# A change to a kernel

A Trainium2 kernel in raw Bass. Each change is traced through the code before it is run; then its result is given, and at the end why.

## The inputs

The reference program's inputs, by name, type and shape:

~~~text
L0_attn_x: float32 [4, 2048, 256]
L0_attn_Wq: float32 [256, 256]
L0_attn_Wk: float32 [256, 256]
L0_attn_Wv: float32 [256, 256]
L0_attn_Wo: float32 [256, 256]
L0_attn_bo: float32 [256]
L0_ffn_w1: float32 [8, 256, 128]
L0_ffn_b1: float32 [8, 128]
L0_ffn_w2: float32 [8, 128, 256]
L0_ffn_b2: float32 [8, 256]
L0_ffn_centroids: float32 [8, 256]
L0_ffn_w_route: float32 [8, 256]
~~~

## The kernel

This version passes the check below. Parts that the changes do not touch are left out, as marked.

~~~python
from contextlib import ExitStack
import concourse.bass as bass
from concourse import mybir
F32 = mybir.dt.float32
BF16 = mybir.dt.bfloat16
F32R = mybir.dt.float32r
I32 = mybir.dt.int32
ALU = mybir.AluOpType
ACT = mybir.ActivationFunctionType
AX = mybir.AxisListType
P = 128
B, N, D = 4, 2048, 256
H, HD = 16, 16
E, F = 8, 128
CH = 512
NC = N // CH
NCH = B * NC
TT = CH // P
KD = D // P
# ... lines 20 to 25 left out
PRODUCTS = ((0, 0), (0, 1), (1, 0))
LEAD = 2
def done(n):
    return n + 1 + LEAD
def two_before(n):
    return n - 1 + LEAD
def wait_alone(eng, semaphore, value, passed):
    eng.wait_ge(semaphore, value)
    eng.sem_inc(passed, 1)
def layer_kernel(nc, x, wqkv, wo, bo, w1, b1, w2, b2, cent, wr, cos, sin, tri, ident, out):
    ctx = ExitStack()
    with ctx:
        def sb(name, shape, dt=F32):
            return ctx.enter_context(nc.sbuf_tensor(name, shape, dt))
        def sem(name):
            return ctx.enter_context(nc.semaphore(name))
# ... lines 42 to 44 left out
        bank = ctx.enter_context(nc.psum_tensor("bank", [P, 8, CH], F32))
        ident_sb = sb("ident_sb", [P, P])
# ... lines 47 to 53 left out
def load_const(nc, ctx, sb, sem, ident, ident_sb):
    loaded = sem("ident_loaded")
    with nc.Block() as block:
        @block.sync
        def _(sp):
            sp.dma_start(ident_sb[:], ident).then_inc(loaded, 16)
            sp.wait_ge(loaded, 16)
def project(nc, ctx, x, wqkv, cos, sin, ident_sb, bank, parts_dram, v_dram):
    def sb(name, shape, dt=F32):
        return ctx.enter_context(nc.sbuf_tensor(name, shape, dt))
    def sem(name):
        return ctx.enter_context(nc.semaphore(name))
    NT = 2 * KD
    w_in = sb("a_w_in", [P, KD, 3 * D])
    w = [sb(f"a_w{i}", [P, KD, 3 * D], F32R) for i in range(2)]
    cos_sb = sb("cos_sb", [P, N])
    sin_sb = sb("sin_sb", [P, N])
    x_sb = [sb(f"a_x{u}", [P, TT, D]) for u in range(2)]
    xn = [sb(f"a_xn{u}", [P, TT, D]) for u in range(2)]
    xnT = [[sb(f"a_xnT{u}{i}", [P, KD, CH], F32R) for i in range(2)] for u in range(2)]
    stats = sb("a_stats", [P, TT, 6])
# ... lines 75 to 80 stand in the diff
    rot = [sb(f"a_rot{u}", [P, NT, CH]) for u in range(2)]
    rest = sb("a_rest", [P, NT, CH])
    parts = [sb(f"a_parts{u}", [P, 3, NT, CH], BF16) for u in range(2)]
    v_sb = [sb(f"a_v{u}", [P, TT, H, 2 * HD]) for u in range(2)]
    passed = sem("a_passed")
    weights_loaded = sem("a_weights_loaded")
    x_loaded = [sem(f"a_x_loaded{u}") for u in range(2)]
    parts_stored = [sem(f"a_parts_stored{u}") for u in range(2)]
    v_stored = [sem(f"a_v_stored{u}") for u in range(2)]
    consts_set = sem("a_consts_set")
# ... lines 91 to 96 stand in the diff
    xnT_ready = sem("a_xnT_ready")
    w_high_ready = sem("a_w_high_ready")
    w_ready = sem("a_w_ready")
# ... lines 100 to 119 stand in the diff
    with nc.Block() as block:
        @block.sync
        def _(sp):
            def load_x(n, u):
                sp.dma_start(x_sb[u][:], x[bass.ds(n * CH, CH), :].rearrange("(t p) d -> p t d", p=P))\
                  .then_inc(x_loaded[u], 16)
            load_x(0, 0)
            sp.dma_start(w_in[:], wqkv.rearrange("(k p) n -> p k n", p=P)).then_inc(weights_loaded, 16)
# ... lines 128 to 136 stand in the diff
                for t in range(TT):
                    sp.dma_start(v_dram[bass.ds(b, 1), :, :, c * TT + t, :].rearrange("o p g r -> p (o g) r"),
                                 v_sb[u][:, t].rearrange("p (g j) r -> p g (j r)", g=NG)).then_inc(v_stored[u], 16)
                wait_alone(sp, part2_ready, done(n) * 2, passed)
                for i in range(3):
                    for q in range(2):
                        sp.dma_start(parts_dram[i, q, bass.ds(b, 1), :, c * CH:(c + 1) * CH]
                                     .rearrange("o (k p) t -> p (o k) t", p=P),
                                     parts[u][:, i, KD * q:KD * (q + 1)]).then_inc(parts_stored[u], 16)
            over_chunks(body)(sp)
            for u in range(2):
                sp.wait_ge(v_stored[u], 16 * TT * (NCH // 2 + 1))
                sp.wait_ge(parts_stored[u], 16 * 6 * (NCH // 2 + 1))
        @block.tensor
        def _(pe):
            def transposes(n, u):
                pe.wait_ge(xn_ready, done(n))
                pe.wait_ge(xnT_ready, done(n) - 1)
                for k in range(KD):
                    for t in range(TT):
                        mm = pe.transpose(bank[:, k, t * P:(t + 1) * P], xn[u][:, t, k * P:(k + 1) * P], ident_sb[:])
                mm.then_inc(xnT_summed, 1)
# ... lines 159 to 177 stand in the diff
                    for k in range(KD):
                        for i, (a, z) in enumerate(PRODUCTS):
                            mm = pe.matmul(bank[:, 6 + t // 2, (t % 2) * D:(t % 2 + 1) * D],
                                           xnT[u][a][:, k, t * P:(t + 1) * P], w[z][:, k, 2 * D:3 * D],
                                           start=(k + i == 0), stop=(k == KD - 1 and i == 2))
                mm.then_inc(v_summed, 1)
            over_chunks(body)(pe)
# ... lines 185 to 224 stand in the diff
        @block.gpsimd
# ... lines 226 to 231 stand in the diff
                pool.sem_inc(v_stored[u], 16 * TT)
            def rests(n, u, q):
                of = slice(KD * q, KD * (q + 1))
                pool.wait_ge(part0_ready, n * 2 + q + 1)
                nc.gpsimd.tensor_tensor(rest[:, of], rot[u][:, of], parts[u][:, 0, of],
                                        ALU.subtract).then_inc(rest_ready, 1)
            def last_part(n, u, q):
                of = slice(KD * q, KD * (q + 1))
# ... lines 240 to 260 stand in the diff
                ins.then_inc(ln_step, 1)
                wait_alone(dve, ln_step, n * LN_STEPS + 1, passed)
# ... lines 263 to 282 stand in the diff
                nc.vector.stream_shuffle(swapped[q][:], bank[:, 2 + KD * q:2 + KD * (q + 1), :],
# ... lines 284 to 304 stand in the diff
        return ctx.enter_context(nc.sbuf_tensor(name, shape, dt))
    def sem(name):
        return ctx.enter_context(nc.semaphore(name))
# ... lines 308 to 316 left out
    passed = sem("b_passed")
# ... lines 318 to 342 left out
            def load(b, g, u):
                for to, picked, q in ((q_sb, QPART, 0), (k_sb, KPART, 1)):
                    for r, part in enumerate(picked):
                        sp.dma_start(to[u][r * HD:(r + 1) * HD, :, :],
                                     parts_dram[part, q, bass.ds(b, 1), g * JH * HD:(g + 1) * JH * HD, :]
                                     .rearrange("o (j d) t -> d (o j) t", d=HD)).then_inc(qkv_loaded[u], 16)
                sp.dma_start(v_sb[u][:].rearrange("p k j r -> p (k j r)"),
                             v_dram[bass.ds(b, 1), :, g].rearrange("o p k r -> (o p) (k r)")).then_inc(qkv_loaded[u], 16)
# ... lines 351 to 455 left out
def experts(nc, ctx, x, wo, bo, w1, b1, w2, b2, cent, wr, ident_sb, bank, att_dram, out):
    def sb(name, shape, dt=F32):
        return ctx.enter_context(nc.sbuf_tensor(name, shape, dt))
    def sem(name):
        return ctx.enter_context(nc.semaphore(name))
    wo_in = sb("c_wo_in", [P, KD, D])
    w1_in = sb("c_w1_in", [P, KD, E, F])
    w2_in = sb("c_w2_in", [P, E, D])
    wo_sb = [sb(f"c_wo{i}", [P, KD, D], F32R) for i in range(2)]
    bo_sb = sb("c_bo", [P, TT, D])
    w1_sb = [sb(f"c_w1{i}", [P, KD, E, F], F32R) for i in range(2)]
    b1_sb = sb("c_b1", [P, E])
    w2_sb = [sb(f"c_w2{i}", [P, E, D], F32R) for i in range(2)]
    b2_sb = sb("c_b2", [E, D])
# ... lines 470 to 475 left out
    minus_half = sb("c_minus_half", [P, TT])
# ... lines 477 to 479 left out
    x_sb = [sb(f"c_x{u}", [P, TT, D]) for u in range(2)]
    x2 = [sb(f"c_x2{u}", [P, TT, D]) for u in range(2)]
    xn = [sb(f"c_xn{u}", [P, TT, D]) for u in range(2)]
    xnT32 = [sb(f"c_xnT32{u}", [P, KD, CH]) for u in range(2)]
    xnT = [[sb(f"c_xnT{u}{i}", [P, KD, CH], F32R) for i in range(2)] for u in range(2)]
    scoresT = sb("c_scoresT", [P, P])
    stats = sb("c_stats", [P, TT, 6])
    mv = sb("c_mv", [P, TT, 2])
    var_eps = sb("c_var_eps", [P, TT])
    rstd = sb("c_rstd", [P, TT])
    sq = sb("c_sq", [P, TT])
    root = sb("c_root", [P, TT])
    length = [sb(f"c_length{u}", [P, TT]) for u in range(2)]
# ... lines 493 to 499 left out
    gates = [sb(f"c_gates{u}", [P, TT, E]) for u in range(2)]
    gatesT = sb("c_gatesT", [E, CH])
    HB = 4
    hid32 = [sb(f"c_hid32{i}", [P, CH]) for i in range(HB)]
    hid = [sb(f"c_hid{i}", [P, E, CH], F32R) for i in range(2)]
    acc = [sb(f"c_acc{u}", [P, TT, D]) for u in range(2)]
    y = [sb(f"c_y{u}", [P, TT, D]) for u in range(2)]
    passed = sem("c_passed")
    weights_loaded = sem("c_weights_loaded")
    att_loaded = [sem(f"c_att_loaded{u}") for u in range(2)]
    out_stored = [sem(f"c_out_stored{u}") for u in range(2)]
    consts_set = sem("c_consts_set")
    cent_step = sem("c_cent_step")
    cent_rooted = sem("c_cent_rooted")
# ... lines 514 to 519 stand in the diff
    rstd_ready = sem("c_rstd_ready")
    xn_ready = sem("c_xn_ready")
    xnT_summed = sem("c_xnT_summed")
    xnT_high_ready = sem("c_xnT_high_ready")
    xnT_ready = sem("c_xnT_ready")
    weights_high = sem("c_weights_high")
    weights_ready = sem("c_weights_ready")
    att_high = sem("c_att_high")
    att_ready = sem("c_att_ready")
    scoresT_summed = sem("c_scoresT_summed")
    scoresT_ready = sem("c_scoresT_ready")
    hid32_ready = sem("c_hid32_ready")
    hid_high = sem("c_hid_high")
    scores_summed = sem("c_scores_summed")
    gate_step = sem("c_gate_step")
    exps_ready = sem("c_exps_ready")
    gates_ready = sem("c_gates_ready")
    gatesT_summed = sem("c_gatesT_summed")
    gatesT_ready = sem("c_gatesT_ready")
    hid_summed = sem("c_hid_summed")
    hid_ready = sem("c_hid_ready")
# ... lines 541 to 556 stand in the diff
            def load(n, u):
                sp.dma_start(att_sb[u][:], att_dram[bass.ds(n, 1)].rearrange("o (k p) t -> p (o k) t", p=P))\
                  .then_inc(att_loaded[u], 16)
                sp.dma_start(x_sb[u][:], x[bass.ds(n * CH, CH), :].rearrange("(t p) d -> p t d", p=P))\
                  .then_inc(att_loaded[u], 16)
            weights = [(cent_sb[:], cent), (wr_sb[:], wr), (wo_in[:], wo.rearrange("(k p) n -> p k n", p=P)),
                       (w1_in[:, 0], w1[:, 0:P, :].rearrange("e p f -> p e f")),
# ... lines 564 to 590 stand in the diff
                            mm = pe.matmul(bank[:, 2 + t // 2, (t % 2) * D:(t % 2 + 1) * D],
                                           att[u][a][:, k, t * P:(t + 1) * P], wo_sb[z][:, k, :],
                                           start=(k + i == 0), stop=(k == KD - 1 and i == 2))
                mm.then_inc(o_summed, 1)
            def turned(n, u):
                pe.wait_ge(xn_ready, done(n))
                pe.wait_ge(xnT_ready, done(n) - 1)
                for k in range(KD):
                    for t in range(TT):
                        mm = pe.transpose(bank[:, 4 + k, t * P:(t + 1) * P], xn[u][:, t, k * P:(k + 1) * P], ident_sb[:])
                mm.then_inc(xnT_summed, 1)
            def routed(n, u):
                pe.wait_ge(xnT_ready, done(n))
                for k in range(KD):
                    for t in range(TT):
                        mm = pe.matmul(bank[32 * t:32 * (t + 1), 2, 0:P], route[:, k, :],
                                       xnT32[u][:, k, t * P:(t + 1) * P], start=(k == 0), stop=(k == KD - 1))
                mm.then_inc(scoresT_summed, 1)
# ... lines 609 to 714 stand in the diff
            nc.gpsimd.memset(minus_half[:], -0.5).then_inc(consts_set, 1)
            nc.gpsimd.memset(half[:], 0.5).then_inc(consts_set, 1)
            pool.wait_ge(consts_set, 2)
            pool.wait_ge(cent_step, 2)
# ... lines 719 to 749 stand in the diff
            for u in range(2):
                dve.sem_inc(out_stored[u], 16)
            dve.wait_ge(weights_loaded, 16 * WEIGHTS)
# ... lines 753 to 758 stand in the diff
            nc.vector.reciprocal(cent_n[:], cent_s[:]).then_inc(cent_step, 1)
            dve.wait_ge(cent_step, 3)
            nc.vector.tensor_scalar(cent_sb[:], cent_sb[:], cent_n[:, 0:1], None, ALU.mult).then_inc(cent_step, 1)
            dve.wait_ge(routeT_summed, 1)
# ... lines 763 to 802 stand in the diff
                if stage == 4:
                    wait_alone(dve, gate_step, n * GATE_STAGES + stage, passed)
                elif stage > 0:
                    dve.wait_ge(gate_step, n * GATE_STAGES + stage)
                if stage == 0:
                    dve.wait_ge(xn_ready, done(n))
                    link(nc.vector.tensor_scalar(length[u][:], length[u][:], 1e-12, None, ALU.max))
                if stage == 1:
                    link(nc.vector.reciprocal(length[u][:], length[u][:]))
                if stage == 2:
# ... lines 813 to 836 left out
                if stage == 10:
                    nc.vector.tensor_tensor(gates[u][:], kept[:], total[:].unsqueeze(2).to_broadcast([P, TT, E]),
                                            ALU.mult).then_inc(gates_ready, 1)
            def add(n, i, u, m):
                e, a = m // 2, m % 2
                dve.wait_ge(y_summed, n * YB + m + 1)
                if m >= 2:
                    dve.wait_ge(y_added, n * YB + m - 1 + LEAD * YB)
                if e < E:
                    for t in (2 * a, 2 * a + 1):
                        ins = nc.vector.scalar_tensor_tensor(
                            out=acc[u][:, t], in0=bank[:, 6 + m % 2, (t % 2) * D:(t % 2 + 1) * D],
                            scalar=gates[u][:, t, e:e + 1], in1=(x2 if e == 0 else acc)[u][:, t],
                            op0=ALU.mult, op1=ALU.add)
                else:
                    if a == 0:
                        dve.wait_ge(out_stored[u], 16 * (i + 1))
                    ins = nc.vector.tensor_tensor(y[u][:, 2 * a:2 * a + 2],
# ... lines 855 to 874 stand in the diff
    import concourse.bacc as bacc
    from concourse.bass_utils import run_bass_kernel_spmd
# ... lines 877 to 899 left out
~~~

## The check

Each version is built for the chip and then run in the instruction-level simulator with its race detector on. The run must end, and the outputs must be finite and agree with the reference within bounds. A version can fail by a data race, a semaphore race, a deadlock, NaN or inf, wrong values, a read of memory that it has not written, or a refusal by the build. The simulator fills memory that was never written with NaN and refuses most reads of bytes that still belong to an earlier tile.

## Change 1, to the kernel above

~~~diff
--- before.py
+++ after.py
@@ -75,6 +75,7 @@
     mv = sb("a_mv", [P, TT, 2])
     std = sb("a_std", [P, TT, 1])
     rstd = sb("a_rstd", [P, TT, 1])
+    shift = sb("a_shift", [P, TT, 1])
     eps = sb("a_eps", [P, 1])
     cosed = [sb(f"a_cosed{q}", [P, KD, CH]) for q in range(2)]
     swapped = [sb(f"a_swapped{q}", [P, KD, CH]) for q in range(2)]
@@ -91,6 +92,8 @@
     ln_step = sem("a_ln_step")
     var_ready = sem("a_var_ready")
     std_ready = sem("a_std_ready")
+    shift_ready = sem("a_shift_ready")
+    halves_ready = sem("a_halves_ready")
     xn_ready = sem("a_xn_ready")
     xnT_summed = sem("a_xnT_summed")
     xnT_high_ready = sem("a_xnT_high_ready")
@@ -100,20 +103,21 @@
     qk_summed = sem("a_qk_summed")
     v_summed = sem("a_v_summed")
     v_ready = sem("a_v_ready")
+    q_step = sem("a_q_step")
     rope_step = sem("a_rope_step")
-    rot_ready = sem("a_rot_ready")
+    rot_ready = [sem("a_q_rot_ready"), sem("a_k_rot_ready")]
     part0_ready = sem("a_part0_ready")
     rest_ready = sem("a_rest_ready")
     part1_ready = sem("a_part1_ready")
     part2_ready = sem("a_part2_ready")
-    LN_STEPS, ROPE_STEPS = 2, 3 * 2
+    LN_STEPS, ROPE_STEPS = 2, 2 + 2
     def over_chunks(body):
         def run(eng):
             with eng.Fori(0, B - 1) as b:
                 for c in range(NC):
-                    body(eng, b, c, False)
+                    body(eng, b, c, NC)
             for c in range(NC):
-                body(eng, B - 1, c, c == NC - 1)
+                body(eng, B - 1, c, NC - 1 - c)
         return run
     def halves(b, c):
         return b * (NC // 2) + c // 2 + 1
@@ -128,9 +132,9 @@
             sp.dma_start(cos_sb[:], cos).then_inc(weights_loaded, 16)
             sp.dma_start(sin_sb[:], sin).then_inc(weights_loaded, 16)
             load_x(1, 1)
-            def body(sp, b, c, last):
+            def body(sp, b, c, ahead):
                 n, u = b * NC + c, c % 2
-                if not (isinstance(n, int) and n + 2 >= NCH):
+                if ahead >= 2:
                     wait_alone(sp, xn_ready, done(n), passed)
                     load_x(n + 2, u)
                 wait_alone(sp, v_ready, done(n), passed)
@@ -159,19 +163,21 @@
             pe.sem_inc(xnT_summed, LEAD)
             transposes(0, 0)
             pe.wait_ge(w_ready, 1)
-            def body(pe, b, c, last):
+            def body(pe, b, c, ahead):
                 n, u = b * NC + c, c % 2
                 pe.wait_ge(xnT_ready, done(n))
                 for t in range(NT):
-                    if t % KD == 0:
-                        pe.wait_ge(rot_ready, n * 2 + t // KD + 1)
+                    if t == 0:
+                        pe.wait_ge(rot_ready[0], n + 1)
+                    if t == KD:
+                        pe.wait_ge(halves_ready, n + 1)
                     for k in range(KD):
                         for i, (a, z) in enumerate(PRODUCTS):
                             mm = pe.matmul(bank[:, 2 + t, :], w[a][:, k, t * P:(t + 1) * P], xnT[u][z][:, k, :],
                                            start=(k + i == 0), stop=(k == KD - 1 and i == 2))
                     if t % KD == KD - 1:
                         mm.then_inc(qk_summed, 1)
-                if not last:
+                if ahead >= 1:
                     transposes(n + 1, 1 - u)
                 pe.wait_ge(v_ready, done(n) - 1)
                 for t in range(TT):
@@ -185,40 +191,52 @@
         @block.scalar
         def _(act):
             act.sem_inc(v_ready, LEAD)
+            act.sem_inc(xn_ready, LEAD)
             act.wait_ge(weights_loaded, 48)
             nc.scalar.copy(w[0][:], w_in[:]).then_inc(w_high_ready, 1)
             def spread(n):
                 act.wait_ge(var_ready, n + 1)
                 nc.scalar.activation(std[:], mv[:, :, 1:2], ACT.Sqrt, bias=eps[:, 0:1]).then_inc(std_ready, 1)
+            def normed(n, u):
+                act.wait_ge(shift_ready, n + 1)
+                act.wait_ge(xnT_summed, two_before(n))
+                for t in range(TT):
+                    ins = nc.scalar.activation(xn[u][:, t], x_sb[u][:, t], ACT.Identity, bias=shift[:, t],
+                                               scale=rstd[:, t])
+                ins.then_inc(xn_ready, 1)
             def turned(n, u):
                 act.wait_ge(xnT_summed, done(n))
                 nc.scalar.copy(xnT[u][0][:], bank[:, 0:KD, :]).then_inc(xnT_high_ready, 1)
             def part(i, n, u, q):
                 of = slice(KD * q, KD * (q + 1))
                 if i == 0:
-                    act.wait_ge(rot_ready, (n + 1) * 2 + q + 1)
+                    act.wait_ge(rot_ready[q], n + 2)
                     nc.scalar.copy(parts[u][:, 0, of], rot[u][:, of]).then_inc(part0_ready, 1)
                 else:
                     act.wait_ge(rest_ready, n * 2 + q + 1)
                     nc.scalar.copy(parts[u][:, 1, of], rest[:, of]).then_inc(part1_ready, 1)
             act.wait_ge(consts_set, 3)
             spread(0)
+            normed(0, 0)
+            spread(1)
             turned(0, 0)
-            def body(act, b, c, last):
+            def body(act, b, c, ahead):
                 n, u = b * NC + c, c % 2
-                if not last:
-                    spread(n + 1)
+                if ahead >= 1:
+                    normed(n + 1, 1 - u)
                 act.wait_ge(parts_stored[u], 16 * 6 * halves(b, c))
                 part(0, n, u, 0)
-                if not last:
+                if ahead >= 1:
                     turned(n + 1, 1 - u)
+                if ahead >= 2:
+                    spread(n + 2)
+                part(1, n, u, 0)
                 act.wait_ge(v_summed, n + 1)
                 act.wait_ge(v_stored[u], 16 * TT * halves(b, c))
                 for a in range(2):
                     ins = nc.scalar.copy(v_sb[u][:, 2 * a:2 * a + 2, :, 0:HD],
                                          bank[:, 6 + a, :].rearrange("p (t h d) -> p t h d", t=2, h=H))
                 ins.then_inc(v_ready, 1)
-                part(1, n, u, 0)
                 part(0, n, u, 1)
                 part(1, n, u, 1)
             over_chunks(body)(act)
@@ -226,6 +244,7 @@
         def _(pool):
             nc.gpsimd.memset(eps[:], 1e-5).then_inc(consts_set, 1)
             pool.sem_inc(part2_ready, LEAD * 2)
+            pool.sem_inc(rot_ready[1], 1)
             for u in range(2):
                 nc.gpsimd.memset(v_sb[u][:, :, :, HD:2 * HD], 1.0).then_inc(consts_set, 1)
                 pool.sem_inc(parts_stored[u], 16 * 6)
@@ -240,21 +259,21 @@
                 pool.wait_ge(part1_ready, n * 2 + q + 1)
                 nc.gpsimd.tensor_tensor(parts[u][:, 2, of], rest[:, of], parts[u][:, 1, of],
                                         ALU.subtract).then_inc(part2_ready, 1)
-            def body(pool, b, c, last):
+            def body(pool, b, c, ahead):
                 n, u = b * NC + c, c % 2
                 rests(n, u, 0)
                 last_part(n, u, 0)
+                pool.wait_ge(halves_ready, n + 2)
+                nc.gpsimd.tensor_tensor(rot[u][:, KD:], cosed[1][:], swapped[1][:], ALU.add).then_inc(rot_ready[1], 1)
                 rests(n, u, 1)
                 last_part(n, u, 1)
             over_chunks(body)(pool)
         @block.vector
         def _(dve):
-            dve.sem_inc(xn_ready, LEAD)
-            dve.sem_inc(rot_ready, 2)
+            dve.sem_inc(rot_ready[0], 1)
+            dve.sem_inc(halves_ready, 1)
             dve.sem_inc(xnT_ready, LEAD)
-            dve.wait_ge(w_high_ready, 1)
-            nc.vector.tensor_tensor(w[1][:], w_in[:], w[0][:].bitcast(F32), ALU.subtract).then_inc(w_ready, 1)
-            def norm(n, loads, u):
+            def statistics(n, loads, u):
                 dve.wait_ge(x_loaded[u], 16 * loads)
                 for t in range(TT):
                     ins = nc.vector.bn_stats(stats[:, t], x_sb[u][:, t])
@@ -263,20 +282,18 @@
                 for t in range(TT):
                     ins = nc.vector.bn_aggr(mv[:, t], stats[:, t])
                 ins.then_inc(var_ready, 1)
+            def factors(n):
                 dve.wait_ge(std_ready, n + 1)
+                dve.wait_ge(xn_ready, done(n) - 1)
                 nc.vector.reciprocal(rstd[:], std[:]).then_inc(ln_step, 1)
                 dve.wait_ge(ln_step, n * LN_STEPS + 2)
-                dve.wait_ge(xnT_summed, two_before(n))
-                for t in range(TT):
-                    ins = nc.vector.tensor_scalar(xn[u][:, t], x_sb[u][:, t], mv[:, t, 0:1], rstd[:, t],
-                                                  ALU.subtract, ALU.mult)
-                ins.then_inc(xn_ready, 1)
+                nc.vector.scalar_tensor_tensor(out=shift[:], in0=mv[:, :, 0:1], scalar=-1.0, in1=rstd[:],
+                                               op0=ALU.mult, op1=ALU.mult).then_inc(shift_ready, 1)
             def lows(n, u):
                 dve.wait_ge(xnT_high_ready, n + 1)
                 nc.vector.tensor_tensor(xnT[u][1][:], bank[:, 0:KD, :], xnT[u][0][:].bitcast(F32),
                                         ALU.subtract).then_inc(xnT_ready, 1)
             def rotate(n, u, c, q):
-                of = slice(KD * q, KD * (q + 1))
                 def table(of_angles):
                     return of_angles[:, c * CH:(c + 1) * CH].unsqueeze(1).to_broadcast([P, KD, CH])
                 wait_alone(dve, qk_summed, n * 2 + q + 1, passed)
@@ -284,21 +301,33 @@
                                          [i ^ 1 for i in range(32)]).then_inc(rope_step, 1)
                 nc.vector.tensor_tensor(cosed[q][:], bank[:, 2 + KD * q:2 + KD * (q + 1), :], table(cos_sb),
                                         ALU.mult).then_inc(rope_step, 1)
-                dve.wait_ge(rope_step, n * ROPE_STEPS + 3 * q + 1)
-                nc.vector.tensor_tensor(swapped[q][:], swapped[q][:], table(sin_sb), ALU.mult).then_inc(rope_step, 1)
-                dve.wait_ge(rope_step, n * ROPE_STEPS + 3 * q + 3)
-                nc.vector.tensor_tensor(rot[u][:, of], cosed[q][:], swapped[q][:], ALU.add).then_inc(rot_ready, 1)
-            norm(0, 1, 0)
+                dve.wait_ge(rope_step, n * ROPE_STEPS + 2 * q + 1)
+                ins = nc.vector.tensor_tensor(swapped[q][:], swapped[q][:], table(sin_sb), ALU.mult)
+                if q == 1:
+                    ins.then_inc(halves_ready, 1)
+                    return
+                ins.then_inc(q_step, 1)
+                dve.wait_ge(q_step, n + 1)
+                nc.vector.tensor_tensor(rot[u][:, 0:KD], cosed[0][:], swapped[0][:], ALU.add).then_inc(rot_ready[0], 1)
+            statistics(0, 1, 0)
+            factors(0)
+            dve.wait_ge(w_high_ready, 1)
+            nc.vector.tensor_tensor(w[1][:], w_in[:], w[0][:].bitcast(F32), ALU.subtract).then_inc(w_ready, 1)
+            statistics(1, 1, 1)
+            factors(1)
             lows(0, 0)
-            def body(dve, b, c, last):
+            def body(dve, b, c, ahead):
                 n, u = b * NC + c, c % 2
-                if not last:
-                    norm(n + 1, halves(b, c + 1), 1 - u)
                 dve.wait_ge(part2_ready, two_before(n) * 2)
                 rotate(n, u, c, 0)
-                if not last:
+                if ahead >= 2:
+                    statistics(n + 2, halves(b, c) + 1, u)
+                if ahead >= 1:
                     lows(n + 1, 1 - u)
+                dve.wait_ge(rot_ready[1], n + 1)
                 rotate(n, u, c, 1)
+                if ahead >= 2:
+                    factors(n + 2)
             over_chunks(body)(dve)
 def attend(nc, ctx, tri, bank, parts_dram, v_dram, att_dram):
     def sb(name, shape, dt=F32):
@@ -514,6 +543,7 @@
     routeT_summed = sem("c_routeT_summed")
     route_ready = sem("c_route_ready")
     o_summed = sem("c_o_summed")
+    x_added = sem("c_x_added")
     x2_ready = sem("c_x2_ready")
     ln_step = sem("c_ln_step")
     var_ready = sem("c_var_ready")
@@ -541,16 +571,17 @@
     y_summed = sem("c_y_summed")
     y_added = sem("c_y_added")
     YB = (E + 1) * TT // 2
+    LN_STEPS = 2
     GATE_STAGES = 10
     WEIGHTS = 8 + TT
     with nc.Block() as block:
-        def over_chunks(body):
+        def over_chunks(body, apart=1):
             def run(eng):
-                with eng.Fori(0, NCH // 2 - 1) as i:
-                    body(eng, i, 0, False)
-                    body(eng, i, 1, False)
-                body(eng, NCH // 2 - 1, 0, False)
-                body(eng, NCH // 2 - 1, 1, True)
+                with eng.Fori(0, NCH // 2 - apart) as i:
+                    for u in range(2):
+                        body(eng, i, u, 2 * i + u, 2 * apart)
+                for n in range(NCH - 2 * apart, NCH):
+                    body(eng, n // 2, n % 2, n, NCH - 1 - n)
             return run
         @block.sync
         def _(sp):
@@ -564,27 +595,28 @@
                        (w1_in[:, 1], w1[:, P:D, :].rearrange("e p f -> p e f")), (b1_sb[:], b1),
                        (w2_in[:], w2.rearrange("e f d -> f e d")), (b2_sb[:], b2)]
             weights += [(bo_sb[:, t], bo.partition_broadcast(P)) for t in range(TT)]
+            load(0, 0)
             for k, (to, source) in enumerate(weights):
                 sp.dma_start(to, source).then_inc(weights_loaded, 16)
-            load(0, 0)
             load(1, 1)
-            def body(sp, i, u, last):
-                n = 2 * i + u
-                if not isinstance(i, int):
-                    wait_alone(sp, x2_ready, done(n), passed)
-                    load(n + 2, u)
-                wait_alone(sp, y_added, (done(n)) * YB, passed)
+            sp.wait_ge(att_ready, 1)
+            sp.wait_ge(x_added, 1)
+            load(2, 0)
+            def body(sp, i, u, n, ahead):
+                if ahead >= 3:
+                    sp.wait_ge(att_ready, n + 2)
+                    wait_alone(sp, x_added, n + 2, passed)
+                    load(n + 3, 1 - u)
+                wait_alone(sp, y_added, done(n) * YB, passed)
                 sp.dma_start(out[bass.ds(n * CH, CH), :].rearrange("(t p) d -> p t d", p=P), y[u][:])\
                   .then_inc(out_stored[u], 16)
-            over_chunks(body)(sp)
+            over_chunks(body, apart=2)(sp)
             for u in range(2):
                 sp.wait_ge(out_stored[u], 16 * (NCH // 2 + 1))
         @block.tensor
         def _(pe):
             def projected(n, u):
                 pe.wait_ge(att_ready, n + 1)
-                pe.wait_ge(gates_ready, done(n) - 1)
-                pe.wait_ge(gatesT_ready, two_before(n))
                 for t in range(TT):
                     for k in range(KD):
                         for i, (a, z) in enumerate(PRODUCTS):
@@ -609,106 +641,132 @@
             def scored_back(n):
                 pe.wait_ge(scoresT_ready, n + 1)
                 pe.transpose(bank[:, 2, P:2 * P], scoresT[:], ident_sb[:]).then_inc(scores_summed, 1)
+            def first_product(n, u, e):
+                pe.wait_ge(xnT_ready, done(n))
+                pe.wait_ge(hid32_ready, n * E + e - 1 + LEAD * E)
+                for k in range(KD):
+                    for i, (a, z) in enumerate(PRODUCTS):
+                        mm = pe.matmul(bank[:, e % 2, :], w1_sb[a][:, k, e, :], xnT[u][z][:, k, :],
+                                       start=(k + i == 0), stop=(k == KD - 1 and i == 2))
+                mm.then_inc(hid_summed, 1)
+            def second_product(n, e):
+                pe.wait_ge(hid_ready, n * E + e + 1)
+                for t in range(TT):
+                    m = e * TT // 2 + t // 2
+                    if t % 2 == 0:
+                        pe.wait_ge(y_added, n * YB + m - 1 + LEAD * YB)
+                    for i, (a, z) in enumerate(PRODUCTS):
+                        mm = pe.matmul(bank[:, 6 + m % 2, (t % 2) * D:(t % 2 + 1) * D],
+                                       hid[a][:, e, t * P:(t + 1) * P], w2_sb[z][:, e, :],
+                                       start=(i == 0), stop=(i == 2))
+                    if t % 2 == 1:
+                        mm.then_inc(y_summed, 1)
+            def turned_gates(n, u):
+                pe.wait_ge(gates_ready, n + 1)
+                for t in range(TT):
+                    mm = pe.transpose(bank[0:E, 3, t * P:(t + 1) * P], gates[u][:, t, :], ident_sb[:])
+                mm.then_inc(gatesT_summed, 1)
+            def last_bias(n):
+                pe.wait_ge(gatesT_ready, n + 1)
+                for t in range(TT):
+                    m = E * TT // 2 + t // 2
+                    if t % 2 == 0:
+                        pe.wait_ge(y_added, n * YB + m - 1 + LEAD * YB)
+                    mm = pe.matmul(bank[:, 6 + m % 2, (t % 2) * D:(t % 2 + 1) * D],
+                                   gatesT[:, t * P:(t + 1) * P], b2_sb[:], start=True, stop=True)
+                    if t % 2 == 1:
+                        mm.then_inc(y_summed, 1)
             pe.sem_inc(xnT_summed, LEAD)
             pe.wait_ge(weights_loaded, 16 * WEIGHTS)
+            pe.wait_ge(weights_ready, 1)
+            projected(0, 0)
             pe.wait_ge(cent_step, 4)
             for k in range(KD):
                 pe.transpose(bank[:, 4, k * 2 * E:k * 2 * E + E], cent_sb[:, k * P:(k + 1) * P], ident_sb[0:E, 0:E])
                 mm = pe.transpose(bank[:, 4, k * 2 * E + E:(k + 1) * 2 * E], wr_sb[:, k * P:(k + 1) * P], ident_sb[0:E, 0:E])
             mm.then_inc(routeT_summed, 1)
             pe.wait_ge(route_ready, 2)
-            pe.wait_ge(weights_ready, 1)
-            projected(0, 0)
             turned(0, 0)
+            pe.wait_ge(x2_ready, 1)
+            projected(1, 1)
+            pe.wait_ge(weights_ready, 2)
+            for e in range(E):
+                first_product(0, 0, e)
+            turned(1, 1)
             routed(0, 0)
             scored_back(0)
-            def body(pe, i, u, last):
-                n = 2 * i + u
-                if not last:
-                    projected(n + 1, 1 - u)
+            pe.wait_ge(weights_ready, 3)
+            def body(pe, i, u, n, ahead):
                 for e in range(E):
-                    pe.wait_ge(hid32_ready, n * E + e - 1 + LEAD * E)
-                    for k in range(KD):
-                        for i, (a, z) in enumerate(PRODUCTS):
-                            mm = pe.matmul(bank[:, e % 2, :], w1_sb[a][:, k, e, :], xnT[u][z][:, k, :],
-                                           start=(k + i == 0), stop=(k == KD - 1 and i == 2))
-                    mm.then_inc(hid_summed, 1)
-                if not last:
-                    turned(n + 1, 1 - u)
-                pe.wait_ge(gates_ready, done(n))
-                for t in range(TT):
-                    mm = pe.transpose(bank[0:E, 3, t * P:(t + 1) * P], gates[u][:, t, :], ident_sb[:])
-                mm.then_inc(gatesT_summed, 1)
-                for e in range(E):
-                    if e == 1 and not last:
-                        routed(n + 1, 1 - u)
-                    if e == 2 and not last:
+                    second_product(n, e)
+                    if ahead >= 1:
+                        first_product(n + 1, 1 - u, e)
+                    if e == 0:
+                        turned_gates(n, u)
+                        if ahead >= 1:
+                            routed(n + 1, 1 - u)
+                    if e == 1 and ahead >= 1:
                         scored_back(n + 1)
-                    pe.wait_ge(hid_ready, n * E + e + 1)
-                    for t in range(TT):
-                        m = e * TT // 2 + t // 2
-                        if t % 2 == 0:
-                            pe.wait_ge(y_added, n * YB + m - 2 + LEAD * YB + 1)
-                        for i, (a, z) in enumerate(PRODUCTS):
-                            mm = pe.matmul(bank[:, 6 + m % 2, (t % 2) * D:(t % 2 + 1) * D],
-                                           hid[a][:, e, t * P:(t + 1) * P], w2_sb[z][:, e, :],
-                                           start=(i == 0), stop=(i == 2))
-                        if t % 2 == 1:
-                            mm.then_inc(y_summed, 1)
-                pe.wait_ge(gatesT_ready, done(n))
-                for t in range(TT):
-                    m = E * TT // 2 + t // 2
-                    if t % 2 == 0:
-                        pe.wait_ge(y_added, n * YB + m - 2 + LEAD * YB + 1)
-                    mm = pe.matmul(bank[:, 6 + m % 2, (t % 2) * D:(t % 2 + 1) * D],
-                                   gatesT[:, t * P:(t + 1) * P], b2_sb[:], start=True, stop=True)
-                    if t % 2 == 1:
-                        mm.then_inc(y_summed, 1)
+                    if e == 4 and ahead >= 2:
+                        pe.wait_ge(gate_step, (n + 1) * GATE_STAGES + 3)
+                        pe.wait_ge(gatesT_ready, n + 1)
+                        projected(n + 2, u)
+                if ahead >= 2:
+                    turned(n + 2, u)
+                last_bias(n)
             over_chunks(body)(pe)
         @block.scalar
         def _(act):
             act.sem_inc(hid32_ready, LEAD * E)
-            act.sem_inc(gatesT_ready, LEAD)
             def att_highs(n, i, u):
                 act.wait_ge(att_loaded[u], 32 * (i + 1))
-                act.wait_ge(x2_ready, two_before(n))
+                act.wait_ge(o_summed, n - 1) if not isinstance(n, int) or n >= 2 else None
                 nc.scalar.copy(att[u][0][:], att_sb[u][:]).then_inc(att_high, 1)
             def turned(n, u):
                 act.wait_ge(xnT_summed, done(n))
                 nc.scalar.copy(xnT[u][0][:], bank[:, 4:4 + KD, :]).then_inc(xnT_high_ready, 1)
+                nc.scalar.copy(xnT32[u][:], bank[:, 4:4 + KD, :]).then_inc(xnT_high_ready, 1)
             def scores_out(n):
                 act.wait_ge(scoresT_summed, n + 1)
                 nc.scalar.copy(scoresT[:], bank[:, 2, 0:P]).then_inc(scoresT_ready, 1)
             def exped(n):
                 act.wait_ge(gate_step, n * GATE_STAGES + 6)
                 nc.scalar.activation(exps[:], shifted[:], ACT.Exp).then_inc(exps_ready, 1)
+            def hidden(n, e):
+                act.wait_ge(hid_summed, n * E + e + 1)
+                if not isinstance(n, int) or n * E + e >= HB:
+                    act.wait_ge(hid_ready, n * E + e + 1 - HB)
+                nc.scalar.activation(hid32[e % HB][:], bank[:, e % 2, :], ACT.Gelu, bias=b1_sb[:, e:e + 1])\
+                  .then_inc(hid32_ready, 1)
+                act.wait_ge(hid32_ready, n * E + e + 1 + LEAD * E)
+                nc.scalar.copy(hid[0][:, e, :], hid32[e % HB][:]).then_inc(hid_high, 1)
             act.wait_ge(weights_loaded, 16 * WEIGHTS)
             nc.scalar.copy(wo_sb[0][:], wo_in[:]).then_inc(weights_high, 1)
             att_highs(0, 0, 0)
             nc.scalar.copy(w1_sb[0][:], w1_in[:]).then_inc(weights_high, 1)
+            att_highs(1, 0, 1)
             nc.scalar.copy(w2_sb[0][:], w2_in[:]).then_inc(weights_high, 1)
-            att_highs(1, 0, 1)
             turned(0, 0)
+            for e in range(E):
+                hidden(0, e)
+            turned(1, 1)
             scores_out(0)
             exped(0)
-            def body(act, i, u, last):
-                n = 2 * i + u
+            def body(act, i, u, n, ahead):
                 for e in range(E):
-                    act.wait_ge(hid_summed, n * E + e + 1)
-                    act.wait_ge(hid_ready, n * E + e + 1 - HB) if e >= HB else None
-                    nc.scalar.activation(hid32[e % HB][:], bank[:, e % 2, :], ACT.Gelu, bias=b1_sb[:, e:e + 1])\
-                      .then_inc(hid32_ready, 1)
-                    act.wait_ge(hid32_ready, n * E + e + 1 + LEAD * E)
-                    nc.scalar.copy(hid[0][:, e, :], hid32[e % HB][:]).then_inc(hid_high, 1)
-                if not last:
-                    turned(n + 1, 1 - u)
-                act.wait_ge(gatesT_summed, n + 1)
-                nc.scalar.copy(gatesT[:], bank[0:E, 3, :]).then_inc(gatesT_ready, 1)
-                if not last:
-                    scores_out(n + 1)
-                    if not isinstance(i, int):
+                    if ahead >= 1:
+                        hidden(n + 1, e)
+                    if e == 0:
+                        act.wait_ge(gatesT_summed, n + 1)
+                        nc.scalar.copy(gatesT[:], bank[0:E, 3, :]).then_inc(gatesT_ready, 1)
+                        if ahead >= 1:
+                            scores_out(n + 1)
+                    if e == 2 and ahead >= 2:
                         att_highs(n + 2, i + 1, u)
-                    exped(n + 1)
+                    if e == 5 and ahead >= 1:
+                        exped(n + 1)
+                if ahead >= 2:
+                    turned(n + 2, u)
             over_chunks(body)(act)
         @block.gpsimd
         def _(pool):
@@ -719,31 +777,46 @@
             nc.gpsimd.tensor_tensor(cent_s[:], cent_n[:], half[0:E, 0:1], ALU.pow).then_inc(cent_rooted, 1)
             def roots(n):
                 pool.wait_ge(var_ready, n + 1)
+                nc.gpsimd.tensor_tensor(rstd[:], var_eps[:], minus_half[:], ALU.pow).then_inc(rstd_ready, 1)
                 nc.gpsimd.tensor_tensor(root[:], sq[:], half[:], ALU.pow).then_inc(rstd_ready, 1)
-                nc.gpsimd.tensor_tensor(rstd[:], var_eps[:], minus_half[:], ALU.pow).then_inc(rstd_ready, 1)
             def att_lows(n, u):
                 pool.wait_ge(att_high, n + 1)
                 nc.gpsimd.tensor_tensor(att[u][1][:], att_sb[u][:], att[u][0][:].bitcast(F32),
                                         ALU.subtract).then_inc(att_ready, 1)
+            def x_and_bias(n, i, u):
+                pool.wait_ge(att_loaded[u], 32 * (i + 1))
+                if not isinstance(n, int) or n >= 2:
+                    pool.wait_ge(y_added, (n - 2) * YB + 2 + LEAD * YB)
+                nc.gpsimd.tensor_tensor(x2[u][:], x_sb[u][:], bo_sb[:], ALU.add).then_inc(x_added, 1)
+            def low(n, e):
+                pool.wait_ge(hid_high, n * E + e + 1)
+                nc.gpsimd.tensor_tensor(hid[1][:, e, :], hid32[e % HB][:], hid[0][:, e, :].bitcast(F32),
+                                        ALU.subtract).then_inc(hid_ready, 1)
+            pool.wait_ge(weights_loaded, 16 * WEIGHTS)
             att_lows(0, 0)
+            x_and_bias(0, 0, 0)
             att_lows(1, 1)
             roots(0)
-            def body(pool, i, u, last):
-                n = 2 * i + u
+            x_and_bias(1, 0, 1)
+            for e in range(E):
+                low(0, e)
+                if e == 1:
+                    roots(1)
+            def body(pool, i, u, n, ahead):
                 for e in range(E):
-                    pool.wait_ge(hid_high, n * E + e + 1)
-                    nc.gpsimd.tensor_tensor(hid[1][:, e, :], hid32[e % HB][:], hid[0][:, e, :].bitcast(F32),
-                                            ALU.subtract).then_inc(hid_ready, 1)
-                    if e == 2 and not last:
-                        roots(n + 1)
-                if not isinstance(i, int):
-                    att_lows(n + 2, u)
+                    if ahead >= 1:
+                        low(n + 1, e)
+                    if ahead >= 2:
+                        if e == 1:
+                            x_and_bias(n + 2, i + 1, u)
+                        if e == 2:
+                            att_lows(n + 2, u)
+                        if e == 5:
+                            roots(n + 2)
             over_chunks(body)(pool)
         @block.vector
         def _(dve):
-            dve.sem_inc(x2_ready, LEAD)
             dve.sem_inc(xn_ready, LEAD)
-            dve.sem_inc(gates_ready, LEAD)
             dve.sem_inc(xnT_ready, LEAD)
             nc.vector.memset(route[:], 0.0).then_inc(route_ready, 1)
             dve.sem_inc(y_added, LEAD * YB)
@@ -753,6 +826,8 @@
             nc.vector.tensor_tensor(cent_sq[:], cent_sb[:], cent_sb[:], ALU.mult).then_inc(cent_step, 1)
             dve.wait_ge(cent_step, 1)
             nc.vector.tensor_reduce(cent_n[:], cent_sq[:], AX.X, ALU.add).then_inc(cent_step, 1)
+            dve.wait_ge(weights_high, 1)
+            nc.vector.tensor_tensor(wo_sb[1][:], wo_in[:], wo_sb[0][:].bitcast(F32), ALU.subtract).then_inc(weights_ready, 1)
             dve.wait_ge(cent_rooted, 1)
             nc.vector.tensor_scalar(cent_s[:], cent_s[:], 1e-12, None, ALU.max).then_inc(cent_rooted, 1)
             dve.wait_ge(cent_rooted, 2)
@@ -763,40 +838,37 @@
             dve.wait_ge(route_ready, 1)
             nc.vector.tensor_copy(route[:, :, 0:2 * E], bank[:, 4, 0:KD * 2 * E].rearrange("p (k e) -> p k e", k=KD))\
               .then_inc(route_ready, 1)
-            for k, (to, source) in enumerate(((wo_sb, wo_in), (w1_sb, w1_in), (w2_sb, w2_in))):
-                dve.wait_ge(weights_high, k + 1)
-                ins = nc.vector.tensor_tensor(to[1][:], source[:], to[0][:].bitcast(F32), ALU.subtract)
-            ins.then_inc(weights_ready, 1)
             def lows(n, u):
-                dve.wait_ge(xnT_high_ready, n + 1)
-                nc.vector.tensor_copy(xnT32[u][:], bank[:, 4:4 + KD, :])
+                dve.wait_ge(xnT_high_ready, 2 * (n + 1))
                 nc.vector.tensor_tensor(xnT[u][1][:], bank[:, 4:4 + KD, :], xnT[u][0][:].bitcast(F32),
                                         ALU.subtract).then_inc(xnT_ready, 1)
-            def norm(n, i, u):
-                dve.wait_ge(att_loaded[u], 32 * (i + 1))
-                nc.vector.tensor_tensor(x2[u][:], x_sb[u][:], bo_sb[:], ALU.add).then_inc(ln_step, 1)
-                dve.wait_ge(ln_step, n * 3 + 1)
-                dve.wait_ge(o_summed, n + 1)
-                nc.vector.tensor_tensor(x2[u][:], bank[:, 2:4, :].rearrange("p a (b d) -> p (a b) d", b=2), x2[u][:],
-                                        ALU.add).then_inc(x2_ready, 1)
-                dve.wait_ge(x2_ready, done(n))
-                for t in range(TT):
-                    ins = nc.vector.bn_stats(stats[:, t], x2[u][:, t])
-                ins.then_inc(ln_step, 1)
-                wait_alone(dve, ln_step, n * 3 + 2, passed)
-                for t in range(TT):
-                    ins = nc.vector.bn_aggr(mv[:, t], stats[:, t])
-                ins.then_inc(ln_step, 1)
-                dve.wait_ge(ln_step, n * 3 + 3)
-                nc.vector.tensor_scalar(sq[:], mv[:, :, 1], float(D), None, ALU.mult)
-                nc.vector.tensor_scalar(var_eps[:], mv[:, :, 1], 1e-5, None, ALU.add).then_inc(var_ready, 1)
-                dve.wait_ge(rstd_ready, 2 * (n + 1))
-                dve.wait_ge(xnT_summed, two_before(n))
-                nc.vector.tensor_tensor(length[u][:], root[:], rstd[:], ALU.mult)
-                for t in range(TT):
-                    ins = nc.vector.tensor_scalar(xn[u][:, t], x2[u][:, t], mv[:, t, 0:1], rstd[:, t:t + 1],
-                                                  ALU.subtract, ALU.mult)
-                ins.then_inc(xn_ready, 1)
+            def norm(n, u, stage):
+                if stage == 0:
+                    dve.wait_ge(x_added, n + 1)
+                    dve.wait_ge(o_summed, n + 1)
+                    nc.vector.tensor_tensor(x2[u][:], bank[:, 2:4, :].rearrange("p a (b d) -> p (a b) d", b=2), x2[u][:],
+                                            ALU.add).then_inc(x2_ready, 1)
+                if stage == 1:
+                    dve.wait_ge(x2_ready, n + 1)
+                    for t in range(TT):
+                        ins = nc.vector.bn_stats(stats[:, t], x2[u][:, t])
+                    ins.then_inc(ln_step, 1)
+                if stage == 2:
+                    wait_alone(dve, ln_step, n * LN_STEPS + 1, passed)
+                    for t in range(TT):
+                        ins = nc.vector.bn_aggr(mv[:, t], stats[:, t])
+                    ins.then_inc(ln_step, 1)
+                    dve.wait_ge(ln_step, n * LN_STEPS + 2)
+                    nc.vector.tensor_scalar(sq[:], mv[:, :, 1], float(D), None, ALU.mult)
+                    nc.vector.tensor_scalar(var_eps[:], mv[:, :, 1], 1e-5, None, ALU.add).then_inc(var_ready, 1)
+                if stage == 3:
+                    dve.wait_ge(rstd_ready, 2 * (n + 1))
+                    dve.wait_ge(xnT_summed, two_before(n))
+                    nc.vector.tensor_tensor(length[u][:], root[:], rstd[:], ALU.mult)
+                    for t in range(TT):
+                        ins = nc.vector.tensor_scalar(xn[u][:, t], x2[u][:, t], mv[:, t, 0:1], rstd[:, t:t + 1],
+                                                      ALU.subtract, ALU.mult)
+                    ins.then_inc(xn_ready, 1)
             def gate(n, u, stage):
                 def link(ins):
                     ins.then_inc(gate_step, 1)
@@ -855,20 +927,28 @@
                                                   bank[:, 6 + m % 2, :].rearrange("p (b d) -> p b d", b=2),
                                                   acc[u][:, 2 * a:2 * a + 2], ALU.add)
                 ins.then_inc(y_added, 1)
-            norm(0, 0, 0)
+            for stage in range(4):
+                norm(0, 0, stage)
+            dve.wait_ge(weights_high, 2)
+            nc.vector.tensor_tensor(w1_sb[1][:], w1_in[:], w1_sb[0][:].bitcast(F32), ALU.subtract).then_inc(weights_ready, 1)
             lows(0, 0)
+            for stage in range(4):
+                norm(1, 1, stage)
+            dve.wait_ge(weights_high, 3)
+            nc.vector.tensor_tensor(w2_sb[1][:], w2_in[:], w2_sb[0][:].bitcast(F32), ALU.subtract).then_inc(weights_ready, 1)
+            lows(1, 1)
             for stage in range(GATE_STAGES + 1):
                 gate(0, 0, stage)
-            def body(dve, i, u, last):
-                n = 2 * i + u
-                if not last:
-                    norm(n + 1, i + u, 1 - u)
-                    lows(n + 1, 1 - u)
-                dve.wait_ge(gates_ready, done(n))
+            def body(dve, i, u, n, ahead):
+                dve.wait_ge(gates_ready, n + 1)
                 for m in range(YB):
                     add(n, i, u, m)
-                    if not last and 0 <= m - 7 <= GATE_STAGES:
-                        gate(n + 1, 1 - u, m - 7)
+                    if ahead >= 1 and 0 <= m - 4 <= GATE_STAGES:
+                        gate(n + 1, 1 - u, m - 4)
+                    if ahead >= 2 and m in (9, 10, 11, 13):
+                        norm(n + 2, u, (9, 10, 11, 13).index(m))
+                if ahead >= 2:
+                    lows(n + 2, u)
             over_chunks(body)(dve)
 def kernel(**inputs):
     import numpy as np
~~~

### Trace

1. Hunks in order.
   - Project: adds `shift`, `shift_ready`, `halves_ready` and `q_step`. `rot_ready` becomes a pair and ROPE_STEPS becomes 4. `over_chunks` passes `ahead`.
   - Project sync: `load_x` is gated by `ahead >= 2`.
   - Project PE: bank 2..5 reuse waits on `rot_ready[0]` and `halves_ready`.
   - Project ACT: `normed` writes xn.
   - Project Pool: the k-half rope add.
   - Project DVE: `statistics`, `factors`, and a new `rotate`.
   - Experts: adds `x_added`, `LN_STEPS` and `apart`. The load runs three ahead, PE is software-pipelined by one chunk, ACT takes xnT32, Pool adds x plus bias, and DVE norm is staged.

2. Project loop. With `ahead = NC` (4) for b = 0..2 and then 3, 2, 1, 0, n+2 is at most 15 whenever `ahead >= 2`. `Fori(0, B - 1)` must exclude its upper bound, since the static tail covers B-1.

3. Is xn's writer guarded? `normed(n)` waits `shift_ready` n+1 and `xnT_summed, two_before(n)` = n+1. With LEAD 2 that means n-1 transposes, through chunk n-2, which used the same u. That closes. x_sb is reloaded after `xn_ready, done(n)`, which needs all of ACT's reads. `ins.then_inc` sits on the last of four ACT instructions; ACT is strict FIFO, so the last one's completion stands for the others.

4. Single buffers rstd, shift, std and mv. `factors(n)` waits `xn_ready, done(n)-1` = n+2, meaning n normeds, through n-1. So rstd and shift are free.
   - Std: `spread(n)` writes std while `factors(n-1)` may be reading it. `spread(n+2)` follows `normed(n+1)` in ACT order, which waited `shift_ready` n+2, after the reciprocal of n+1. Closed.
   - Mv: `bn_aggr(n+2)` overwrites mv, read by `factors(n+1)`'s shift op and by `spread(n+1)`. `std_ready` n+2 was seen by DVE. The shift op is an earlier DVE reader, so this is write-after-read in one queue. In body n, `rotate(n,0)`'s wait on `rope_step`, which DVE's later shuffle increments, lies between them.
   - ln_step: `statistics` increments once and waits n*2+1; the reciprocal makes n*2+2. Counts agree. The shift op reads rstd after that wait.

5. Project prologue order. DVE: statistics(0) and factors(0) need std_ready 1. ACT copies w[0], waits consts_set 3 and runs spread(0), normed(0), then spread(1), which needs var_ready 2. DVE after factors(0) does w[1], statistics(1), then factors(1), which needs std_ready 2 and xn_ready 3; LEAD 2 plus normed(0) gives 3. Then lows(0) needs xnT_high from turned(0), which needs transposes(0), which needs xn_ready 3. No cycle.

6. Project body 0.
   - PE waits xnT_ready 3 and rot_ready[0] 1 (seeded), and sums q. For k it needs halves_ready 1 (seeded). Then transposes(1) needs xn_ready 4 and xnT_ready 3.
   - ACT normed(1) needs shift_ready 2 and xnT_summed 2. part(0,0,q0) needs rot_ready[0] 2, given by DVE rotate(0,0). turned(1) follows, then spread(2) needs var_ready 3 from statistics(2).
   - DVE statistics(2) needs x_loaded[0] 32, so halves(0,0)+1 = 2. `load_x(2)` is issued on xn_ready 3. lows(1) needs turned(1). rotate(0,1) waits rot_ready[1] 1 (seeded). factors(2) needs std_ready 3 and xn_ready 4.
   - Loads for c=1: halves(b,1)+1 = 2 for n+2 = 3. For c=2, halves = 2, so 3. Correct.

7. Is sync stuck behind v_ready? Body n in sync waits v_ready done(n) and part2_ready done(n)*2 before the load for n+3. DVE body 1 needs x(3), loaded in sync body 1, after body 0's part2_ready 6. Pool's chunk 0 parts need rot_ready[1] from halves_ready 2, from rotate(0,1), which is before DVE body 1. ACT part(0,0,1) is in body 0 of ACT. No cycle. ACT's spread(2) needs statistics(2), DVE body 0 before lows(1); turned(1) precedes spread(2) in ACT and needs only transposes(1).

8. Bank reuse in project. Bank 2-3 for chunk n+1 waits rot_ready[0] n+2, after rotate(n,0)'s q_step wait. The rot add follows q_step, whose op waited rope_step n*4+1. Does that cover cosed's read of the bank? The shuffle is increment 1 and cosed increment 2; waiting for 1 covers only the shuffle. The add reads cosed with only q_step awaited. Increment order on a strict FIFO DVE makes cosed finish before the swapped multiply, whose completion is awaited. Whether the detector credits this in-order completion matters, but the rule holds: a later compute instruction in the same queue signals after the earlier compute ones. Likewise halves_ready covers cosed[1] for Pool and for banks 4-5.

9. rope_step counts per chunk: q=0 gives 2 and q=1 gives 2, total 4; the waits are n*4+1 and n*4+3. At the n*4+3 wait all earlier ones are ordered. cosed[1] and swapped[1] rewrite: `dve.wait_ge(rot_ready[1], n+1)` means n Pool adds done, through n-1. Closed. rot_ready[1] has two incrementers only in the seed, which Pool itself issues in the prologue. rot[u] k-half is rewritten by Pool at n+2: its readers are ACT part 0 of n and Pool rests of n. Pool's own `rests(n,u,1)` waited part0_ready. Closed. For q, part2_ready two_before(n)*2 is kept.

10. Rest and part order. Pool `rests(n+1,0)` overwrites rest[0:KD]; its reader, last_part(n,0), comes before Pool's `rests(n,1)`, whose `rest_ready` ACT awaited before the `part1_ready` that last_part(n,1) waits for, and ACT's part1 was awaited by last_part(n,0). ACT now runs part(1,n,q0) before v: it needs rest_ready, from Pool rests after part0. Fine. part0_ready order is q0, q1. ACT does not wait rot_ready[1] before q1; Pool's add needs halves_ready n+2 from rotate(n,1), which depends on PE's k matmuls. Closed.

11. Experts: `over_chunks(apart=1)`: loop i in 0..6 with ahead 2, so n = 0..13; the tail n = 14, 15 has ahead 1, 0. apart=2: i 0..5, n = 0..11 with ahead 4; the tail 12..15 has ahead 3, 2, 1, 0. Load n+3 up to 15. In body, `load(n + 3, 1 - u)` waits att_ready n+2 and x_added n+2, i.e. chunk n+1, the same parity as n+3. att_lows reading att_sb follows the att_high copy, so att_sb is free. x_sb's sole reader is now Pool. Closed.

12. Load counting: att_loaded[u] at 32*(i+1). `att_highs(n + 2, i + 1, u)` waits 32*(i+2); chunk n+2 is number i+1 of its parity. Right. In tail bodies i = n//2, and add's `out_stored` 16*(i+1) stays right. Pool waits all weights_loaded before bo.

13. ACT `att_highs` waits `o_summed, n - 1`: chunk n-2 projected. att[u][1] by Pool follows att_high. Python precedence makes the conditional cover the whole call. Body value: n+2 passed gives n+1 ≥ 1. x2 rewrite: x_and_bias(n) waits y_added (n-2)*18+2+36. That is m=0,1 of chunk n-2, the e==0 readers of x2. xn's read of x2 by norm is earlier on DVE. Closed.

14. Expert PE body 0: second_product(0,0) needs hid_ready 1 from Pool low(0). first_product(1,1,0) needs xnT_ready done(1) = 4 and hid32_ready 8-1+16 = 23. That is 7 Gelus; bank e%2 is reused after Gelu of e-2. turned_gates(0) needs gates_ready 1, and bank 3 is reused from projected(1), whose reader x2_ready was awaited in the prologue by gates of chunk 0 only transitively: gate(0) follows norm(1) on DVE, and its gates_ready comes later. Closed. routed(1) writes bank 2, columns 0:P, while gate(0) read the scores in 128:256; gates_ready 1 is already seen. The scoresT copy preceded scored_back.

15. hid single buffer: `hidden(n+1,e)` writes hid[0][:,e] while second_product(n,e) must be done. hid_summed (n+1)*8+e+1 comes from first_product(n+1,e), issued after second_product(n,e) on PE, completing in order. low writes hid[1] after hid_high. hid32 ring: hid_ready n*8+e+1-4. Closed, as Pool is the last reader.

16. projected(n+2) at e=4 overwrites banks 2 and 3. It waits gate_step (n+1)*10+3 and gatesT_ready n+1. Bank 2 scores of n+1 are read by gate stages shown only in part (stages 2 to 9 are left out). Gate(n+1) runs at m=4..14 on DVE, so stage 2 is at m=6, which needs y_summed 7, i.e. e=3's second product. At e=4, second_product(n,4) has m=8,9: needs y_added for m=6, 7, produced after add m=7. gate stage 3 at m=7. Stages up to 2 need m=6 only. No cycle. Stages 3 to 9 reading the bank cannot be seen.

17. Norm placement: norm(n+2) stage 0 at m=9 needs o_summed n+3 from projected, after second_product(n,4), whose m=9 summed already; add m=9 preceded it. PE at e=4 needs gate_step stage 3's worth, met by m=6/7. projected(n+2) also needs att_ready n+3: Pool att_lows at e=2 and ACT att_highs at e=2. x_added at Pool e=1 waits y_added n*18+2+36: adds m=0,1. Fine. Roots at Pool e=5 wait var_ready n+3, from DVE stage 2 at m=11; add(11) needs second_product e=5, needing hid_ready of chunk n, already complete. But PE's first_product(n+1,5..7) needs Gelus, which need hid_ready of low(n+1,1..3): Pool passed those. Pool low(n+1,6), low(n+1,7) come after roots; hidden(n+1,7) waits low 3. Fine. Stage 3 at m=13 waits rstd_ready.

18. ACT exped(n+1) at e=5 waits gate_step (n+1)*10+6: stage 5 or so at m=9/10, add(10) needs second_product(n,5). PE reaches it after first_product(n+1,4), needing hid32 Gelu of e=2. Fine; and first_product(5) needs Gelu 3. ACT's hidden(5) comes before exped and needs hid_summed 6, low(1). Gate stage 4 at m=8 is `wait_alone`. Gate later stages at m up to 14 need exps_ready, produced at e=5; second_product(6,7) are independent of gate(n+1). ACT exped needs no later PE.

19. Gate for chunk n+1 uses length. length[u] of n+2 is written at m=13 stage 3, by parity u; gate(n+1) uses 1-u. Stage 3 at m=13 waits xnT_summed two_before(n+2) = n+3: n+1 transposes through n. sq at stage 2 overwritten while Pool root of n+1 reads: rstd_ready was awaited by the DVE in norm(n+1). rstd rewritten by Pool roots(n+2) while DVE xn(n+1) reads: var_ready n+3 is signalled after those in DVE order. Pool's write order swap is harmless; length waits both. mv likewise.

20. xnT32[u] now from ACT: turned(n+2) overwrites xnT32[u] and xnT[u][0]. Readers on PE: routed(n) and first_product(n), both before turned(n+2), so xnT_summed done(n+2) covers them. Banks 4-5 are reused: turned waits `xnT_ready, done(n) - 1`, lows of the chunk before; lows waited both ACT copies at 2*(n+1). Routed reads xnT32 after xnT_ready, which follows. Closed. In the prologue PE turned(0) writes bank 4 after `route_ready` 2. ACT and DVE both touch bank 4 in order.

21. y_added lives: last_bias(n) waits gatesT_ready n+1 and y_added of m-2. turned(n+2) precedes it on PE and waits xn_ready done(n+2), from DVE stage 3 at m=13, before add(16). No cycle: add(14), add(15) need e=7, already issued. DVE stage 10 at m=14 follows. lows(n+2) after m=17 needs ACT turned. Fine. gatesT rewrite by ACT for n+1: gatesT_summed n+2 is issued after last_bias(n). acc[u] rewrite at n+2: the y op of n is covered by the `y_added` waits of chunk n+1's adds on DVE.

22. gates[u] for n+1 rewritten after turned_gates(n-1) and adds of n-1; DVE gate(n+1) follows add(n,m≥4), requiring second_product(n,2), after turned_gates. Closed. gates_ready is no longer seeded; waits are n+1. x2_ready is unseeded; waits n+1 and 1. In the printed gate stages gates_ready appears only as stage 10's increment.

23. Prologue banks: projected(1) writes banks 2-3 after x2_ready 1. routed(0) overwrites bank 2 after first products and turned(1); turned(1) waits xn_ready 4, from norm(1) stage 3, which followed x2(1)'s bank read. Pool roots(1) at e==1 needs var_ready 2, from DVE norm(1), after lows(0) needs turned(0). first_product(0,0) needs xnT_ready 3. ACT hidden(0,4) to hidden(0,7) need low; low(0,2) waits roots(1), whose DVE chain needs o_summed 2, issued earlier. Fine. weights_high/ready order: DVE w2 part waits 3, ACT before turned(0). x_and_bias(1) comes after roots(0) on Pool. roots(0) needs x_added 1 only. Sync load(2,0) needs att_ready 1, x_added 1. att_highs(1) needs load(1,1). No cycle.

24. New operands: ACT Identity with bias `shift[:, t]`, scale `rstd[:, t]`, both [P,1] F32, is legal as the Trainium skill's ScalarE page allows per-partition pointers. Pool's operands are all SBUF. ACT's xnT32 copy reads PSUM, which is allowed. `pe.wait_ge` count waits across seeds: rot_ready[0] is incremented only by DVE, halves_ready only by DVE, xn_ready by ACT in project; each has one incrementer. Semaphore total grows by about five; the total cannot be formed.

25. Weighing. No step led to a failure. The riskiest new access is projected(n+2) overwriting bank 2, closed by `pe.wait_ge(gate_step, (n + 1) * GATE_STAGES + 3)` as far as the printed stages show. Second is the Pool k add reading cosed[1], closed by `halves_ready` signalled after it on the same queue. The remaining doubt is about `wait_alone` not covering a newly multi-increment wait. The forecast is that the version passes.

Verdict before the run: it passes the check (chance of passing: 70 in 100).

### Result

The version passed the check.

## Why change 1 passed

A near version failed with a data race:

~~~text
RaceCondition: Single-core race (core 0)
READ(c_w21) without proper synchronization with prior op WRITE(c_w21) which is DVE instruction #588, but this READ is only synchronized with DVE instructions through #587.
Prior Instruction I-7027 : DVE TensorTensor wait:S[c_weights_high]>=3 out=[dt.float32r@c_w21_set:[[2048, 128], [1, 2048]]] in=[dt.float32@c_w2_in_set:[[2048, 128], [1, 2048]], dt.float32@c_w20_set:[[2048, 128], [1, 2048]]] op=AluOpType.subtract  update:S[c_weights_ready]++1
[cut]
~~~

From that version to this one:

~~~diff
--- before.py
+++ after.py
@@ -696,4 +696,5 @@
             routed(0, 0)
             scored_back(0)
+            pe.wait_ge(weights_ready, 3)
             def body(pe, i, u, n, ahead):
                 for e in range(E):
~~~

The easiest place to break was PE's first read of `w2_sb[1]`. Before the change one `weights_ready` increment followed the three DVE subtractions, and `pe.wait_ge(weights_ready, 1)` covered all the weights. The change gives each subtraction its own increment and moves the `w2_sb[1]` one after `norm(1, 1, stage)`. Counts 1 and 2 now cover only `wo_sb` and `w1_sb`.

`second_product(0, 0)` reads `w2_sb[1]` in its second product. Its own waits do not cover the write: `hid_ready` comes from Pool, and the first `y_added` waits are met by DVE's seed. `pe.wait_ge(weights_ready, 3)` supplies the order. DVE waited `weights_high` 3 before that subtraction, so ACT's copy into `w2_sb[0]` is covered too.

The near version lacks exactly that line. Its message names the read of c_w21, the write as DVE instruction #588, and the read as synchronized only through #587. #587 is likely the last `xn` write of `norm(1, 1, 3)`, seen by PE through `xn_ready` in `turned(1, 1)`.

The rule comes from the message: a read must be synchronized with the instruction that wrote its bytes. The Bass language description likewise requires a wait for a dependency across engines.

On a chip. No chip run of this version is shown, and a pass in the simulator leaves that open.

The trace in hindsight. The forecast was right, but its reasons miss the place that decides the case. Step 23 notes DVE's side, "DVE w2 part waits 3", and no step quotes `pe.wait_ge(weights_ready, 3)`; step 14 checks `second_product` without asking who writes `w2_sb[1]`.

False steps:
- Step 10: "ACT does not wait rot_ready[1] before q1". `part` waits `rot_ready[q]` at n + 2, so with q = 1 it does.
- Step 17: "need hid_ready of low(n+1,1..3)". Those products need Gelus 3 to 5, hence low(n,7), low(n+1,0) and low(n+1,1).
- Step 18: "second_product(6,7) are independent of gate(n+1)". Their `y_added` waits need adds 10 to 13 of chunk n, which DVE issues after stages 5 to 8 of gate(n+1).
- Step 23: "roots(0) needs x_added 1 only". `var_ready` 1 also needs `o_summed` 1.

Step 16 rested partly on left-out gate stages; the pass settles that doubt and step 8's for the simulator only.

To carry over. When one completion count for several prepared buffers is split into a count per buffer and the preparation is spread out, check for each buffer that its first reader on another engine waits for that buffer's own count or for a later one that covers it.
